# A change to a kernel

A Trainium2 kernel in raw Bass for eight cores. Each change is traced through the code before it is run; then its result is given, and at the end why.

## The inputs

From the reference program:

~~~python
kernel_name = 'mk_seq_preln_d1_jaxref_1024_004a15'
def setup_inputs(seed: int = 0):
    np.random.seed(seed)
    _w = jnp.asarray
    def _L0_attn_setup():
        import jax, jax.numpy as jnp
        import numpy as np
        key = jax.random.key(seed)
        ks = jax.random.split(key, 6)
        B, S, E, N, D = (2, 2048, 1024, 16, 64)
        x = jax.random.normal(ks[0], (B, S, E), dtype=jnp.float32)
        proj_weight = jax.random.normal(ks[1], (E, N, D), dtype=jnp.float32) / jnp.sqrt(float(E))
        attn_weight = jax.random.normal(ks[2], (N, D, D), dtype=jnp.float32) * 0.02
        value_weight = jax.random.normal(ks[3], (N, D, D), dtype=jnp.float32) * 0.02
        lim = 1.0 / np.sqrt(E)
        out_w = jax.random.uniform(ks[4], (E, E), dtype=jnp.float32, minval=-lim, maxval=lim)
        out_b = jax.random.uniform(ks[5], (E,), dtype=jnp.float32, minval=-lim, maxval=lim)
        return {'x': x, 'proj_weight': proj_weight, 'attn_weight': attn_weight, 'value_weight': value_weight, 'out_w': out_w, 'out_b': out_b}
    _L0_attn_in = _L0_attn_setup()
    def _L0_ffn_setup():
        import jax, jax.numpy as jnp
        import numpy as np
        HIDDEN = 1024
        INNER = 4096
        def _weight_quant(w):
            scale = 1.0 / jnp.clip(jnp.mean(jnp.abs(w)), 1e-05)
            wq = jnp.clip(jnp.round(w * scale), -1.0, 1.0) / scale
            return w + jax.lax.stop_gradient(wq - w)
        def _act_quant(x):
            scale = 127.0 / jnp.clip(jnp.max(jnp.abs(x), axis=-1, keepdims=True), 1e-05)
            xq = jnp.clip(jnp.round(x * scale), -128.0, 127.0) / scale
            return x + jax.lax.stop_gradient(xq - x)
        def _bitlinear(x, w):
            return jnp.einsum('bsi,oi->bso', _act_quant(x), _weight_quant(w))
        key = jax.random.key(seed)
        k0, k1, k2, k3 = jax.random.split(key, 4)
        x = jax.random.normal(k0, (4, 2048, HIDDEN), dtype=jnp.float32)
        w_gate = jax.random.normal(k1, (INNER, HIDDEN), dtype=jnp.float32) / np.sqrt(HIDDEN)
        w_up = jax.random.normal(k2, (INNER, HIDDEN), dtype=jnp.float32) / np.sqrt(HIDDEN)
        w_down = jax.random.normal(k3, (HIDDEN, INNER), dtype=jnp.float32) / np.sqrt(INNER)
        return {'x': x, 'w_gate': w_gate, 'w_up': w_up, 'w_down': w_down}
    _L0_ffn_in = _L0_ffn_setup()
    _d = {
        "L0_attn_x": _L0_attn_in["x"],
        "L0_attn_proj_weight": _L0_attn_in["proj_weight"],
        "L0_attn_attn_weight": _L0_attn_in["attn_weight"],
        "L0_attn_value_weight": _L0_attn_in["value_weight"],
        "L0_attn_out_w": _L0_attn_in["out_w"],
        "L0_attn_out_b": _L0_attn_in["out_b"],
        "L0_ffn_w_gate": _L0_ffn_in["w_gate"],
        "L0_ffn_w_up": _L0_ffn_in["w_up"],
        "L0_ffn_w_down": _L0_ffn_in["w_down"],
    }
    _x0 = _d["L0_attn_x"]
    _d["L0_attn_x"] = jax.random.normal(jax.random.fold_in(jax.random.key(seed), 1), (4, 4096, 1024), dtype=_x0.dtype)
    del _x0
    return _d
~~~

## The kernel

This version passes the check below. Parts that the changes do not touch are left out, as marked.

~~~python
import numpy as np
import concourse.bass as bass
import concourse.mybir as mybir
from concourse.bass_utils import run_bass_kernel_spmd
from contextlib import ExitStack
F32 = mybir.dt.float32
BF16 = mybir.dt.bfloat16
F8 = mybir.dt.float8e4
ALU = mybir.AluOpType
AFT = mybir.ActivationFunctionType
AX = mybir.AxisListType
M23 = 1.5 * 2.0**23
S, E = 4096, 1024
SEQ = 2048
INNER = 4096
NP = 8
NB = 8
NT = 32
NRC = 32
NBK = 32
NIT = NBK * NRC
NTT = SEQ // 128
NIB = INNER // 512
NCH = 24
BATCH = []
for _n in range(NBK):
    _it = _n * NRC
    for _k in range(12):
        BATCH.append((_it, 2 if _k % 3 == 2 else 3))
        _it += BATCH[-1][1]
# ... lines 31 to 38 stand in the diff
        JOB_AT[48 * (_p - 1) + 3 * (5 + _k) + 2] = _j
for _k in range(16):
    JOB_AT[48 * 7 + 3 * _k + 2] = ("w", _k // 2, _k % 2)
JOB_NO = {j: i for i, j in enumerate(FIRST + [JOB_AT[t] for t in sorted(JOB_AT)])}
def jobs_before(t):
    return len(FIRST) + sum(1 for u in JOB_AT if u < t)
def stored_before(s):
    return sum(1 for u in range(s) if u % 8 >= 2 and u % 4 == s % 4)
def tile_after(s):
    if s < 0 or s % 2:
# ... lines 49 to 61 stand in the diff
    pw_h = nc.dram_tensor("pw", [E, E], F32, kind="ExternalInput").ap()
    awp_h = nc.dram_tensor("awp", [8 * 128, 64], F32, kind="ExternalInput").ap()
    vwt_h = nc.dram_tensor("vwt", [8 * 128, 64], F32, kind="ExternalInput").ap()
    owT_h = nc.dram_tensor("owT", [E, E], F32, kind="ExternalInput").ap()
    ob_h = nc.dram_tensor("ob", [1, E], F32, kind="ExternalInput").ap()
# ... lines 67 to 69 left out
    id32_h = nc.dram_tensor("id32", [128, 128], F32, kind="ExternalInput").ap()
    idbf_h = nc.dram_tensor("idbf", [128, 128], BF16, kind="ExternalInput").ap()
    msk_h = nc.dram_tensor("msk", [8, 16], F32, kind="ExternalInput").ap()
    y_h = nc.dram_tensor("y", [SEQ, E], F32, kind="ExternalOutput").ap()
    h_d = nc.dram_tensor("h_d", [NP, 128, 2, S], BF16, kind="Internal").ap()
    at_d = nc.dram_tensor("at_d", [NTT, 128, NP, 2, 128], BF16, kind="Internal").ap()
    rc_d = nc.dram_tensor("rc_d", [NBK, 2, 512], F32, kind="Internal").ap()
    wgq_h = nc.dram_tensor("wgq", [128, NIB, 8, 512], F8, kind="Internal").ap()
    wuq_h = nc.dram_tensor("wuq", [128, NIB, 8, 512], F8, kind="Internal").ap()
# ... lines 79 to 88 left out
    sem = lambda n: es.enter_context(nc.semaphore(n))
    def alloc(st, n, s, d):
        return st.enter_context(nc.sbuf_tensor(n, s, d))
    def psum(st, n, d=F32, w=512):
        return st.enter_context(nc.psum_tensor(n, [128, w], d))
    id32 = alloc(es, "id32s", [128, 128], F32)
    idb = alloc(es, "idb", [128, 128], BF16)
    ones32 = alloc(es, "ones32", [128, 128], F32)
# ... lines 97 to 99 left out
    asum = alloc(es, "asum", [128, 48], F32)
    asum3 = alloc(es, "asum3", [128, 3], F32)
    wbar = alloc(es, "wbar", [128, 3], F32)
    sw = alloc(es, "sw", [128, 3], F32)
    m23 = alloc(es, "m23", [128, 2], F32)
    mhp = alloc(es, "mhp", [128, NP, NB], F32)
    mh = alloc(es, "mh", [128, NP], F32)
    mhB = alloc(es, "mhB", [128, 16], F32)
    mx = alloc(es, "mx", [8, 2], F32)
    mrhs = alloc(es, "mrhs", [8, 16], F32)
    mq = alloc(es, "mq", [128, 4], F32)
# ... lines 111 to 118 left out
    raw = alloc(at, "raw", [128, 2, 4096], F32)
    hb = alloc(at, "hb", [128, 2, 2, S], BF16)
    bd = alloc(at, "bd", [128, 4, NP, 128], BF16)
    with ExitStack() as p1:
# ... lines 123 to 128 left out
        pw_hi = alloc(p1, "pw_hi", [128, 8, E], BF16)
        pw_lo = alloc(p1, "pw_lo", [128, 8, E], BF16)
# ... lines 131 to 135 left out
    with ExitStack() as p2:
# ... lines 137 to 149 left out
        ps = [psum(p2, f"ps{i}") for i in range(4)]
# ... lines 151 to 153 left out
    pm = ps[5]
    at.close()
    ff = ExitStack()
    f_wg = alloc(ff, "f_wg", [128, NIB, 8, 512], F8)
    f_wu = alloc(ff, "f_wu", [128, NIB, 8, 512], F8)
    f_gq = alloc(ff, "f_gq", [128, INNER], BF16)
    atl = alloc(ff, "atl", [128, 2, NP, 2, 128], BF16)
    xr = alloc(ff, "xr", [128, 2, E], F32)
    obb = alloc(ff, "obb", [128, E], F32)
    f_xT = alloc(ff, "f_xT", [128, 2, E], BF16)
# ... lines 164 to 166 left out
    f_xq = alloc(ff, "f_xq", [128, E], BF16)
    f_sg = alloc(ff, "f_sg", [128, 2, 512], F32)
# ... lines 169 to 171 left out
    f_sc = alloc(ff, "f_sc", [128, 2, 4], F32)
    f_mx = alloc(ff, "f_mx", [128, 16], F32)
    f_fo = alloc(ff, "f_fo", [128, 2], F32)
    f_gu = alloc(ff, "f_gu", [128, INNER], F32)
    f_wd = alloc(ff, "f_wd", [128, 32, E], F8)
# ... lines 177 to 191 stand in the diff
    t_h = sem("t_h"); a_hh = sem("a_hh"); v_hl = sem("v_hl")
    d_hs = [sem(f"d_hs{i}") for i in range(4)]
    d_raw = [sem("d_raw0"), sem("d_raw1")]; a_wa = sem("a_wa")
    v_as = sem("v_as"); v_mh = sem("v_mh"); t_ms = sem("t_ms"); v_ms = sem("v_ms")
    d_hb = [sem("d_hb0"), sem("d_hb1")]
    d_vt = [sem("d_vt0"), sem("d_vt1")]
    t_s = sem("t_s"); a_e = sem("a_e"); v_wl = sem("v_wl"); t_av = sem("t_av")
    v_sm = sem("v_sm"); t_al = sem("t_al"); v_ae = sem("v_ae"); d_t = sem("d_t"); v_rc = sem("v_rc")
    d_rs = sem("d_rs"); d_rb = sem("d_rb"); v_at = sem("v_at")
    g_ah = sem("g_ah"); d_ah = sem("d_ah")
    a_tq = sem("a_tq"); g_ow = sem("g_ow"); o_wq = sem("o_wq")
    d_ob = sem("d_ob"); d_x = [sem(f"d_x{i}") for i in range(4)]; g_xb = sem("g_xb")
    d_atl = [sem("d_atl0"), sem("d_atl1")]
    f_op = sem("f_op"); f_x1 = sem("f_x1")
    d_wg = [sem(f"d_wg{i}") for i in range(NIB)]
# ... lines 207 to 222 stand in the diff
        return hst[:, s % 4, l, :]
    blk = es.enter_context(nc.Block())
    @blk.sync
    def _(sy):
        def load_x(r):
            if r >= 4:
# ... lines 229 to 240 stand in the diff
        for k, src in ((0, awp_h), (1, vwt_h)):
            sv = src.rearrange("(p t d) e -> t d p e", p=NP, t=2)
            for t in range(2):
                sy.dma_start(out=bdf[64 * t:64 * t + 64, k, :, 64 * t:64 * t + 64],
                             in_=sv[t]).then_inc(d_bd, 16)
        for s in range(-1, 64):
            if tile_after(s + 1) is not None:
                r = tile_after(s + 1)
                if r == 4:
                    load_x(4)
                    load_x(5)
                if r + 2 < NT:
                    load_x(r + 2)
# ... lines 254 to 261 stand in the diff
        def load_hb(p):
            sy.dma_start(out=hb[:, p % 2], in_=h_d[p]).then_inc(d_hb[p % 2], 16)
        def turn_h(p):
            for l in range(2):
                src = hb[:, p, l, :] if p < 2 else h_d[p, :, l, :]
                sy.dma_start_transpose(out=vv[p % 2][:, l], in_=src).then_inc(d_vt[p % 2], 16)
        def load_raw(c):
            if c < 2:
                sy.wait_ge(a_wa, 48)
            elif c < NCH + 2:
                sy.wait_ge(a_tq, c - 1)
            sy.dma_start(out=raw[:, c % 2, :], in_=w_chunk(c)).then_inc(d_raw[c % 2], 16)
        sy.wait_ge(v_hl, 58)
        sy.wait_ge(v_ln, NT)
        turn_h(0)
        load_raw(0)
# ... lines 278 to 283 stand in the diff
                sy.wait_ge(o_wq, 16 * NCH)
                for ib in range(NIB):
                    sy.dma_start(out=f_wg[:, ib], in_=wgq_h[:, ib]).then_inc(d_wg[ib], 16)
            if n == 29:
                sy.wait_ge(t_s, 2 * 128 * 7)
                sy.wait_ge(t_av, 48 * 7)
                for ib in range(4):
                    sy.dma_start(out=f_wu[:, ib], in_=wuq_h[:, ib]).then_inc(d_wu[ib], 16)
                sy.dma_start(out=obb[:], in_=ob_h.partition_broadcast(128)).then_inc(d_ob, 16)
            if n == 30:
                sy.wait_ge(d_ah, 16 * 29)
                for i in range(2):
                    sy.dma_start(out=x_row(i),
                                 in_=x_full[i * 128:(i + 1) * 128, :]).then_inc(d_x[i], 16)
                    sy.dma_start(out=atl[:, i], in_=at_d[i]).then_inc(d_atl[i], 16)
            sy.wait_ge(v_sm, n + 1)
# ... lines 300 to 313 stand in the diff
            sy.dma_start(out=rc_d[n].rearrange("h (q c) -> q h c", c=4),
                         in_=rcp[:].rearrange("q (h c) -> q h c", h=2)
                         ).then_inc(d_rs, 16)
            sy.wait_ge(d_rs, 16 * (n + 1))
# ... lines 318 to 321 left out
            if n % 4 == 3 and (n + 1) // 4 + 1 < NP:
                p = (n + 1) // 4
                sy.wait_ge(t_s, 2 * 128 * p)
                for k in range(4):
                    sy.wait_ge(d_hs[k], 16 * stored_before(64 + k))
                load_hb(p + 1)
                sy.wait_ge(t_av, 48 * p)
# ... lines 329 to 355 stand in the diff
        gp.drain()
        for k in range(2):
            gp.tensor_tensor(bd[:, 2 * k + 1], bdf[:, k], bd[:, 2 * k], ALU.subtract)
        gp.drain().then_inc(g_bd, 1)
        for s in range(64):
# ... lines 361 to 363 left out
            gp.wait_ge(v_hl, s + 1)
# ... lines 365 to 424 left out
    def _(te):
        def transpose_tile(r):
# ... lines 427 to 431 left out
            for c in range(8):
                te.transpose(pth[k][:, c * 128:(c + 1) * 128],
                             lhi[:, k, c * 128:(c + 1) * 128], idb[:])
            for c in range(8):
                mm = te.transpose(ptl[k][:, c * 128:(c + 1) * 128],
# ... lines 437 to 457 stand in the diff
                    mm = te.matmul(out[:], bd[:, al, p, :], h[:, hl, k * 512:(k + 1) * 512],
                                   start=(i == 0), stop=(i == 2))
            elif kind == "w":
                te.wait_ge(g_ow, 2)
                for i, (vl, o) in enumerate(((2, ow_hi), (2, ow_lo), (3, ow_hi))):
                    mm = te.matmul(out[:], bd[:, vl, p, :], o[:, p, k * 512:(k + 1) * 512],
# ... lines 464 to 483 stand in the diff
            b, p = s // 8, s % 8
            if p == 0:
                te.wait_ge(a_ht, 4 * b + 4)
                te.wait_ge(v_lt, 4 * b + 4)
            if s >= 4:
                te.wait_ge(v_hl, s - 3)
# ... lines 490 to 511 stand in the diff
                te.wait_ge(a_e, 2 * (BATCH[t - 1][0] + i) + 2)
            elif i == 2:
                last = t - 1 if t == 0 or BATCH[t - 1][1] == 3 else t - 2
                if t:
                    te.wait_ge(a_e, 2 * BATCH[last][0] + 6)
                if t == 0 or jobs_before(t) > jobs_before(last):
                    te.wait_ge(v_ms, jobs_before(t))
            h, q = hb[:, p % 2], qq[p % 2]
            for j, (hl, ql) in enumerate(((0, 0), (0, 1), (1, 0))):
                for hx in range(2):
                    mm = te.matmul(ps[2 * i + hx][:],
# ... lines 523 to 528 left out
        def value(it, w, vl, first=False, last=False):
            rc, v = it % 32, vv[(it // 128) % 2]
            for g in range(4):
                mm = te.matmul(av[32 * g:32 * g + 32, :], v[:, vl, rc, 32 * g:32 * g + 32],
# ... lines 533 to 535 left out
        def batch(t):
# ... lines 537 to 548 left out
            for i, it in enumerate(its):
                te.wait_ge(v_wl, it + 1)
                mm = value(it, wl[i], 0, last=True)
            if t % 12 == 11:
                mm.then_inc(t_al, 1)
            if t % 12 == 0 and n:
                te.wait_ge(v_sm, n)
            for i, it in enumerate(its):
                for g, w in enumerate((whi[i][0], wl[i][0], whi[i][1], wl[i][1])):
                    mm = te.matmul(psm[32 * g:32 * g + 32, :], onesb[:], w,
                                   start=(it % 32 == 0), stop=(it % 32 == 31),
                                   tile_position=(0, 32 * g))
# ... lines 561 to 566 stand in the diff
                    scores(it)
                if t + 1 in JOB_AT:
                    job(*JOB_AT[t + 1], t=t + 1)
            batch(t)
        def out_proj(i):
            te.wait_ge(d_atl[i % 2], 16 * (i // 2 + 1))
            for eh in range(2):
                if i == 0:
                    te.wait_ge(a_e, 2 * NIT)
                    te.wait_ge(v_ms, len(JOB_NO))
                    te.wait_ge(g_ow, 2)
                else:
                    te.wait_ge(f_x1, 2 * (i - 1) + eh + 1)
                    if i >= 3:
                        te.wait_ge(f_y, 2 * (i - 3) + eh + 1)
                for j, (al, o) in enumerate(((0, ow_hi), (0, ow_lo), (1, ow_hi))):
                    for p in range(NP):
                        mm = te.matmul(pf_d[eh][:], atl[:, i % 2, p, al, :],
# ... lines 585 to 610 stand in the diff
                        te.wait_ge(d_wg[ib], 16)
                    if n >= 2:
                        te.wait_ge(f_si, n - 1)
                    for c in range(8):
                        mm = te.matmul(pf_g[n % 2][:], f_xT[:, i % 2, c * 128:(c + 1) * 128],
                                       f_wg[:, ib, c], start=(c == 0), stop=(c == 7))
                    mm.then_inc(f_g, 1)
                    if i == 0:
                        te.wait_ge(d_wu[ib], 16)
                    if n >= 2:
                        te.wait_ge(f_gud, n - 1)
                    for c in range(8):
# ... lines 623 to 660 stand in the diff
            ac.activation(sd[:, k:k + 1], mv[:, k, 1:2], AFT.Sqrt, bias=eps_t[:, 0:1],
                          scale=1.0).then_inc(a_std, 1)
            ac.wait_ge(v_ln, r + 1)
            if r >= 2:
                ac.wait_ge(t_tr, r - 1)
            ac.copy(lhi[:, k, :], lnt[:, k, :]).then_inc(a_hi, 1)
        def tile_hi(r):
            b, t = r // 4, r % 4
            ac.wait_ge(t_tr, r + 1)
            ac.copy(lnT_hi[:, b % 2, :, t * 128:(t + 1) * 128],
# ... lines 671 to 679 stand in the diff
        for s in range(-1, 64):
            if tile_after(s + 1) is not None:
                std_hi(tile_after(s + 1))
            if s < 0:
                continue
            ac.wait_ge(t_h, s + 1)
            if s % 8 >= 2 and stored_before(s):
                ac.wait_ge(d_hs[s % 4], 16 * stored_before(s))
# ... lines 688 to 693 stand in the diff
                ac.wait_ge(d_raw[c % 2], 16 * (c // 2 + 1))
                buf = raw[:, c % 2, o:o + 2048]
                ac.activation(buf, buf, AFT.Abs, accum_out=asum[:, u:u + 1]).then_inc(a_wa, 1)
        for it in range(NIT):
            p, sc = it // 128, (it // 32) % 4
            for hx in range(2):
                if it % 128 == 0 and hx == 0:
                    ac.wait_ge(v_ms, JOB_NO["mb", p] + 1)
                ac.wait_ge(t_s, 2 * it + hx + 1)
                if it >= 6:
                    ac.wait_ge(t_av, OF[it - 6] + 1)
                ac.activation(w32[:, it % 6, 512 * hx:512 * (hx + 1)],
                              ps[2 * (it - BATCH[OF[it]][0]) + hx][:], AFT.Exp,
                              bias=cb[:, p % 2, 2 * sc + hx:2 * sc + hx + 1],
                              scale=1.0 / 64).then_inc(a_e, 1)
            if it % 4 == 3 and it // 32 < NCH:
# ... lines 710 to 713 left out
                if u < 4:
                    ac.activation(buf, buf, AFT.Identity, bias=m23[:, 0:1],
                                  scale=sw[:, c // 8:c // 8 + 1])
                    if u == 3:
                        ac.drain()
                else:
                    if u == 4 and c:
                        ac.wait_ge(o_wq, 16 * c)
                    ac.activation(qb[:, (u - 4) * 1024:(u - 3) * 1024], buf, AFT.Sign,
                                  bias=m23[:, 1:2], scale=1.0, saturate=False)
                    if u == 7:
                        ac.drain().then_inc(a_tq, 1)
        def std(i):
# ... lines 727 to 761 stand in the diff
        v.memset(m23[:, 0:1], M23)
# ... lines 763 to 770 stand in the diff
            v.bn_stats(bn[:, k, 6:12], xa[:, r % 4, 512:1024])
# ... lines 772 to 777 stand in the diff
            if r >= 2:
                v.wait_ge(a_hi, r - 1)
# ... lines 780 to 785 stand in the diff
            if r >= 2:
                v.wait_ge(t_tr, r - 1)
            v.tensor_tensor(llo[:, k, :], lnt[:, k, :], lhi[:, k, :],
                            ALU.subtract).then_inc(v_lo, 1)
        def tile_lo(r):
            b, t = r // 4, r % 4
# ... lines 792 to 799 stand in the diff
            mk = msk[0:np_, 0:2 * np_].rearrange("q (j t) -> q t j", t=2)
# ... lines 801 to 807 stand in the diff
                hi = ow_hi[:, p, k * 512:(k + 1) * 512]
                v.tensor_copy(hi, bank[:])
                v.drain()
                v.tensor_tensor(ow_lo[:, p, k * 512:(k + 1) * 512], bank[:], hi, ALU.subtract)
            elif kind == "q":
                hi = qq[p % 2][:, 0, k * 512:(k + 1) * 512]
                v.tensor_copy(hi, bank[:])
                v.reduce_max(mq[:, k:k + 1], bank[:], axis=AX.X, apply_absolute_value=True)
                v.drain()
# ... lines 817 to 849 stand in the diff
                v.reduce_max(mhp[:, p, b:b + 1], h_part(s, 0), axis=AX.X,
                             apply_absolute_value=True)
                v.tensor_tensor(h_part(s, 1), ph[s % 4][:], h_part(s, 0),
                                ALU.subtract).then_inc(v_hl, 1)
            if r is not None:
# ... lines 855 to 869 stand in the diff
            v.wait_ge(a_e, 2 * it + 2)
            if it >= 6:
                v.wait_ge(t_av, OF[it - 6] + 1)
            v.tensor_tensor(wlo[:, k, :], w32[:, k, :], w16[:, k, 1::2],
                            ALU.subtract).then_inc(v_wl, 1)
        def sums_out(n):
            v.wait_ge(t_av, 12 * n + 12)
            v.tensor_copy(sums[:], psm[:]).then_inc(v_sm, 1)
# ... lines 878 to 897 left out
        for t in range(NBT):
# ... lines 899 to 903 left out
            if n and bt == 0:
                values_out(n - 1)
            if BATCH[t][1] == 3:
# ... lines 907 to 912 stand in the diff
                normed(n - 1)
        values_out(NBK - 1)
        def x_one(i):
            v.wait_ge(g_xb, i + 1)
            for eh in range(2):
                v.wait_ge(f_op, 2 * i + eh + 1)
                xd = x_row(i)[:, eh * 512:(eh + 1) * 512]
                v.tensor_tensor(xd, xd, pf_d[eh][:], ALU.add).then_inc(f_x1, 1)
            v.drain()
# ... lines 922 to 933 left out
        def quant_rows(i):
            k = i % 2
            v.wait_ge(f_std, i + 1)
            v.reciprocal(f_c[:, 2:3], f_c[:, 0:1])
            v.drain()
            v.tensor_scalar(f_c[:, 3:4], f_c[:, 1:2], f_c[:, 2:3], 1e-5, ALU.mult, ALU.max)
            v.drain()
            v.tensor_scalar(f_sc[:, k, 0:1], f_c[:, 3:4], wbar[:, 0:1], 1.0 / 127,
                            ALU.mult, ALU.mult)
            v.tensor_scalar(f_sc[:, k, 1:2], f_c[:, 3:4], wbar[:, 1:2], 1.0 / 127,
                            ALU.mult, ALU.mult)
            v.reciprocal(f_c[:, 4:5], f_c[:, 3:4])
            v.drain()
            v.tensor_scalar(f_c[:, 5:6], f_c[:, 4:5], f_c[:, 2:3], 127.0, ALU.mult, ALU.mult)
            v.drain()
# ... lines 949 to 955 stand in the diff
                v.wait_ge(f_dn, 2 * j + eh + 1)
                xd = x_row(j)[:, eh * 512:(eh + 1) * 512]
                v.scalar_tensor_tensor(xd, pf_d[eh][:], f_fo[:, j % 2:j % 2 + 1], xd,
                                       ALU.mult, ALU.add).then_inc(f_y, 1)
        sums_out(NBK - 1)
# ... lines 961 to 968 stand in the diff
            if i + 1 < NTT:
                x_one(i + 1)
            for ib in range(NIB):
                n = i * NIB + ib
                gu = f_gu[:, ib * 512:(ib + 1) * 512]
                v.wait_ge(f_u, n + 1)
                v.wait_ge(f_si, n + 1)
                v.tensor_tensor(gu, f_sg[:, n % 2, :], pf_u[n % 2][:],
                                ALU.mult).then_inc(f_gud, 1)
# ... lines 978 to 993 left out
            v.drain()
            v.tensor_scalar(f_mx[:, 11:12], f_mx[:, 10:11], f_sc[:, k, 1:2], 127.0,
                            ALU.mult, ALU.mult)
            v.drain()
            for c in range(4):
                gc = f_gu[:, c * 1024:(c + 1) * 1024]
# ... lines 1000 to 1006 stand in the diff
        result(NTT - 1)
    es.close()
    return nc
def kernel(L0_attn_x, L0_attn_proj_weight, L0_attn_attn_weight,
# ... lines 1011 to 1026 left out
    id32 = np.eye(128, dtype=np.float32)
# ... lines 1028 to 1034 left out
        in_maps.append(dict(x_full=xr, pw=pw, awp=aw, vwt=vw, owT=owT, ob=ob,
                            wgT=wgT, wuT=wuT, wdT=wdT, id32=id32, idbf=idbf, msk=msk))
# ... lines 1037 to 1042 left out
~~~

## The check

Each version is built for the chip and then run in the instruction-level simulator with its race detector on. The run must end, and the outputs must be finite and agree with the reference within bounds. A version can fail by a data race, a semaphore race, a deadlock, NaN or inf, wrong values, a read of memory that it has not written, or a refusal by the build. The simulator fills memory that was never written with NaN and refuses most reads of bytes that still belong to an earlier tile.

## Change 1, to the kernel above

~~~diff
--- before.py
+++ after.py
@@ -31,8 +31,8 @@
 NBT = len(BATCH)
 OF = [t for t, (_, _m) in enumerate(BATCH) for _i in range(_m)]
 FIRST = ([("q", 0, k) for k in range(4)] +
-         [("ws",), ("mht",), ("mhb",), ("mt", 0), ("mb", 0)])
-JOB_AT = {}
+         [("mht", 0), ("mhb", 0), ("mt", 0), ("ws",), ("mb", 0)])
+JOB_AT = {2: ("mht", 1), 5: ("mhb", 1)}
 for _p in range(1, NP):
     _jobs = [("q", _p, k) for k in range(4)] + [("mt", _p), ("mb", _p)]
     for _k, _j in enumerate(_jobs):
@@ -49,13 +49,6 @@
         return None
     r = 4 * (s // 8 + 1) + (s % 8) // 2
     return r if r < NT else None
-TR_NO = {("x", 0): 0}
-for _i in range(NTT + 1):
-    if _i + 1 < NTT:
-        TR_NO["x", _i + 1] = len(TR_NO)
-    if _i >= 1:
-        for _c in range(4):
-            TR_NO["g", _i - 1, _c] = len(TR_NO)
 def build_program():
     nc = bass.Bass("TRN2", target_bir_lowering=False)
     x_full = nc.dram_tensor("x_full", [S, E], F32, kind="ExternalInput").ap()
@@ -177,15 +170,18 @@
     f_gT = alloc(ff, "f_gT", [128, INNER], BF16)
     pf_g = [psum(ff, f"pf_g{i}") for i in range(2)]
     pf_u = [psum(ff, f"pf_u{i}") for i in range(2)]
-    pf_t = [psum(ff, f"pf_t{i}", BF16, 1024) for i in range(2)]
+    pf_x = [psum(ff, f"pf_x{i}") for i in range(2)]
     pf_d = [psum(ff, f"pf_d{i}") for i in range(2)]
     ff.close()
+    f_gT2 = f_wg.bitcast(BF16)[:, 0:2].rearrange("q b c n -> q (b c n)")
+    def g_rows(j):
+        return f_gT2 if j == NTT - 1 else f_gT
     def x_row(i):
         return (xr if i % 4 < 2 else xr2)[:, i % 2, :]
-    d_c = sem("d_c"); v_c = sem("v_c"); d_bd = sem("d_bd"); g_bd0 = sem("g_bd0")
+    d_id = sem("d_id"); d_c = sem("d_c"); v_c = sem("v_c"); d_bd = sem("d_bd"); g_bd0 = sem("g_bd0")
     g_bd = sem("g_bd")
     d_xa = [sem(f"d_xa{i}") for i in range(4)]
-    d_pw = [sem(f"d_pw{i}") for i in range(8)]
+    d_pw = [sem(f"d_pw{i}") for i in range(16)]
     a_pw = sem("a_pw"); g_pw = sem("g_pw")
     v_var = sem("v_var"); a_std = sem("a_std"); v_ln = sem("v_ln"); a_hi = sem("a_hi")
     v_lo = sem("v_lo"); t_tr = sem("t_tr"); a_ht = sem("a_ht"); v_lt = sem("v_lt")
@@ -207,16 +203,13 @@
     d_wu = [sem(f"d_wu{i}") for i in range(NIB)]
     d_wd = [sem(f"d_wd{i}") for i in range(4)]
     f_var = sem("f_var"); f_std = sem("f_std"); f_xqd = sem("f_xqd")
-    f_tr = sem("f_tr"); f_te = sem("f_te")
+    d_xt = sem("d_xt"); d_gt = [sem(f"d_gt{i}") for i in range(4)]
     f_g = sem("f_g"); f_si = sem("f_si"); f_u = sem("f_u"); f_gud = sem("f_gud")
     f_gqd = sem("f_gqd"); f_dn = sem("f_dn"); f_y = sem("f_y")
     d_y = [sem(f"d_y{i}") for i in range(4)]
     job_bank = {("q", 0, k): ps[k] for k in range(4)}
-    pm_before, last = {}, None
-    for j in JOB_NO:
-        if j not in job_bank:
-            pm_before[j] = last
-            last = j
+    job_bank.update({("mht", 0): ps[0], ("mhb", 0): ps[1], ("mt", 0): ps[2], ("ws",): ps[0],
+                     ("mb", 0): ps[3]})
     def h_part(s, l):
         if s % 8 < 2:
             return hb[:, s % 8, l, (s // 8) * 512:(s // 8 + 1) * 512]
@@ -229,12 +222,13 @@
                 sy.wait_ge(v_ln, r - 3)
             sy.dma_start(out=xa[:, r % 4, :],
                          in_=x_full[r * 128:(r + 1) * 128, :]).then_inc(d_xa[r % 4], 16)
-        sy.dma_start(out=idb[:], in_=idbf_h).then_inc(d_c, 16)
-        for k in range(8):
-            if k % 2 == 0:
-                load_x(k // 2)
-            sy.dma_start(out=raw[:, k // 4, (k % 4) * E:(k % 4 + 1) * E],
-                         in_=pw_h[k * 128:(k + 1) * 128, :]).then_inc(d_pw[k], 16)
+        sy.dma_start(out=idb[:], in_=idbf_h).then_inc(d_id, 16)
+        for r in range(4):
+            load_x(r)
+        for o in (0, 512):
+            for k in range(8):
+                sy.dma_start(out=raw[:, k // 4, (k % 4) * E + o:(k % 4) * E + o + 512],
+                             in_=pw_h[k * 128:(k + 1) * 128, o:o + 512]).then_inc(d_pw[k + o // 64], 16)
         sy.dma_start(out=id32[:], in_=id32_h).then_inc(d_c, 16)
         sy.dma_start(out=msk[:], in_=msk_h).then_inc(d_c, 16)
         sy.wait_ge(g_bd0, 1)
@@ -254,8 +248,8 @@
             if s >= 8 and s % 2 == 0 and (s - 8) // 2 < NCH:
                 c = (s - 8) // 2
                 if c < 2:
-                    sy.wait_ge(a_pw, 8)
-                    sy.wait_ge(g_pw, 8)
+                    sy.wait_ge(a_pw, 16)
+                    sy.wait_ge(g_pw, 16)
                 else:
                     sy.wait_ge(a_wa, 2 * c - 2)
                 sy.dma_start(out=raw[:, c % 2, :], in_=w_chunk(c)).then_inc(d_raw[c % 2], 16)
@@ -278,6 +272,22 @@
         load_raw(1)
         sy.wait_ge(t_h, 64)
         turn_h(1)
+        def turn_x(i):
+            sy.wait_ge(f_xqd, i + 1)
+            if i >= 2:
+                sy.wait_ge(f_u, (i - 1) * NIB)
+            sy.dma_start_transpose(out=f_xT[:, i % 2, :].rearrange("q (c n) -> q c n", n=128),
+                                   in_=f_xq[:]).then_inc(d_xt, 16)
+        def turn_g(j):
+            if j == NTT - 1:
+                sy.wait_ge(f_g, NTT * NIB)
+            elif j:
+                sy.wait_ge(f_dn, 2 * j)
+            for c in range(4):
+                o = slice(c * 1024, (c + 1) * 1024)
+                sy.wait_ge(f_gqd, 4 * j + c + 1)
+                sy.dma_start_transpose(out=g_rows(j)[:, o].rearrange("q (c n) -> q c n", n=128),
+                                       in_=f_gq[:, o]).then_inc(d_gt[c], 16)
         for n in range(NBK):
             if n == 28:
                 sy.wait_ge(g_ow, 2)
@@ -300,14 +310,6 @@
             for g in range(4):
                 sy.dma_start(out=t16[:, 4 * g:4 * g + 4],
                              in_=sums[32 * g:32 * g + 1, :]).then_inc(d_t, 16)
-            if n == NBK - 1:
-                sy.wait_ge(t_s, 2 * NIT)
-                for ib in range(4, NIB):
-                    sy.dma_start(out=f_wu[:, ib], in_=wuq_h[:, ib]).then_inc(d_wu[ib], 16)
-                sy.wait_ge(t_av, NBT)
-                for i in range(2, 4):
-                    sy.dma_start(out=x_row(i),
-                                 in_=x_full[i * 128:(i + 1) * 128, :]).then_inc(d_x[i], 16)
             sy.wait_ge(v_rc, n + 1)
             if n:
                 sy.wait_ge(v_at, n)
@@ -329,27 +331,41 @@
                 turn_h(p + 1)
             if n + 2 < NCH + 2:
                 load_raw(n + 2)
+        for ib in range(4, NIB):
+            sy.dma_start(out=f_wu[:, ib], in_=wuq_h[:, ib]).then_inc(d_wu[ib], 16)
+        for i in range(2, 4):
+            sy.dma_start(out=x_row(i),
+                         in_=x_full[i * 128:(i + 1) * 128, :]).then_inc(d_x[i], 16)
+        turn_x(0)
         sy.wait_ge(g_ah, NBK)
         sy.wait_ge(d_ah, 16 * NBK)
         for k in range(4):
             sy.dma_start(out=f_wd[:, 8 * k:8 * (k + 1)],
                          in_=wdq_h[:, 8 * k:8 * (k + 1)]).then_inc(d_wd[k], 16)
-        for i in range(2, NTT):
-            if i >= 4:
-                sy.wait_ge(d_y[i % 4], 16 * (i // 4))
-                sy.dma_start(out=x_row(i),
-                             in_=x_full[i * 128:(i + 1) * 128, :]).then_inc(d_x[i % 4], 16)
-            sy.wait_ge(f_op, 2 * (i - 1))
-            sy.dma_start(out=atl[:, i % 2], in_=at_d[i]).then_inc(d_atl[i % 2], 16)
+        for i in range(NTT):
+            if i >= 1:
+                turn_g(i - 1)
+            if i + 2 < NTT:
+                sy.wait_ge(f_op, 2 * (i + 1))
+                sy.dma_start(out=atl[:, i % 2], in_=at_d[i + 2]).then_inc(d_atl[i % 2], 16)
+            if i + 1 < NTT:
+                turn_x(i + 1)
+            if 4 <= i + 2 < NTT:
+                sy.wait_ge(d_y[(i + 2) % 4], 16 * ((i + 2) // 4))
+                sy.dma_start(out=x_row(i + 2),
+                             in_=x_full[(i + 2) * 128:(i + 3) * 128, :]
+                             ).then_inc(d_x[(i + 2) % 4], 16)
+        turn_g(NTT - 1)
     @blk.gpsimd
     def _(gp):
         gp.memset(bdf[:], 0.0)
         gp.drain().then_inc(g_bd0, 1)
-        for k in range(8):
-            src = raw[:, k // 4, (k % 4) * E:(k % 4 + 1) * E]
-            gp.wait_ge(a_pw, k + 1)
-            gp.tensor_tensor(pw_lo[:, k, :], src, pw_hi[:, k, :],
-                             ALU.subtract).then_inc(g_pw, 1)
+        for u in range(16):
+            k, o = u % 8, (u // 8) * 512
+            gp.wait_ge(a_pw, u + 1)
+            gp.tensor_tensor(pw_lo[:, k, o:o + 512],
+                             raw[:, k // 4, (k % 4) * E + o:(k % 4) * E + o + 512],
+                             pw_hi[:, k, o:o + 512], ALU.subtract).then_inc(g_pw, 1)
         gp.wait_ge(d_bd, 64)
         for k in range(2):
             gp.tensor_copy(bd[:, 2 * k], bdf[:, k])
@@ -437,21 +453,20 @@
                                   llo[:, k, c * 128:(c + 1) * 128], idb[:])
             mm.then_inc(t_tr, 1)
         def job(kind, p=0, k=0, t=None):
-            j = (kind, p, k)[:{"q": 3, "w": 3, "mt": 2, "mb": 2}.get(kind, 1)]
+            j = (kind, p, k)[:{"ws": 1, "q": 3, "w": 3}.get(kind, 2)]
             if t is not None:
                 te.wait_ge(a_e, 2 * BATCH[t][0])
-            elif j not in job_bank:
-                if pm_before[j] is not None:
-                    te.wait_ge(v_ms, JOB_NO[pm_before[j]] + 1)
             elif kind == "q":
                 te.wait_ge(a_ht, NT)
                 te.wait_ge(v_lt, NT)
+            elif kind != "ws":
+                te.wait_ge(v_ms, JOB_NO[j])
             out = job_bank.get(j, pm)
             h = hb[:, p % 2]
             if kind == "q":
                 if p == 0:
                     te.wait_ge(g_bd, 1)
-                    te.wait_ge(v_hl, 57)
+                    te.wait_ge(v_hl, 25)
                 elif k == 0 and p >= 2:
                     te.wait_ge(d_hb[p % 2], 16 * (p // 2))
                 for i, (al, hl) in enumerate(((0, 0), (0, 1), (1, 0))):
@@ -464,20 +479,20 @@
                                    start=(i == 0), stop=(i == 2))
             elif kind == "mt":
                 te.wait_ge(v_ms, JOB_NO["q", p, 3] + 1)
-                mm = te.transpose(pm[0:4, 0:128], mq[:], id32[:])
+                mm = te.transpose(out[0:4, 0:128], mq[:], id32[:])
             elif kind == "mb":
-                mm = te.matmul(pm[:, 0:8], ones32[0:4, :], mrhs[0:4, 0:8],
+                mm = te.matmul(out[:, 0:8], ones32[0:4, :], mrhs[0:4, 0:8],
                                start=True, stop=True)
             elif kind == "ws":
                 te.wait_ge(v_as, 1)
-                mm = te.matmul(pm[:, 0:3], ones32[:], asum3[:], start=True, stop=True)
+                mm = te.matmul(out[:, 0:3], ones32[:], asum3[:], start=True, stop=True)
             elif kind == "mht":
-                te.wait_ge(v_mh, 1)
-                mm = te.transpose(pm[0:8, 0:128], mh[:], id32[:])
+                te.wait_ge(v_mh, p + 1)
+                mm = te.transpose(out[0:8, 0:128], mh[:], id32[:])
             else:
-                mm = te.matmul(pm[:, 0:16], ones32[0:8, :], mrhs[:], start=True, stop=True)
+                mm = te.matmul(out[:, 0:16], ones32[0:8, :], mrhs[:], start=True, stop=True)
             mm.then_inc(t_ms, 1)
-        te.wait_ge(d_c, 48)
+        te.wait_ge(d_id, 16)
         for r in range(4):
             transpose_tile(r)
         for s in range(64):
@@ -490,22 +505,33 @@
             for j, (w, l) in enumerate(((pw_hi, lnT_hi), (pw_hi, lnT_lo), (pw_lo, lnT_hi))):
                 for c in range(8):
                     if s == 0 and j == 0:
+                        te.wait_ge(a_pw, c + 1)
+                    if s == 0 and j == 2:
                         te.wait_ge(g_pw, c + 1)
+                    if s == 4 and j == 0 and c == 0:
+                        te.wait_ge(g_pw, 16)
                     mm = te.matmul(ph[s % 4][:], w[:, c, p * 128:(p + 1) * 128],
                                    l[:, b % 2, c, :], start=(j == 0 and c == 0),
                                    stop=(j == 2 and c == 7))
             mm.then_inc(t_h, 1)
             if tile_after(s) is not None:
                 transpose_tile(tile_after(s))
-            if 57 <= s < 61:
-                job("q", 0, s - 57)
-        te.wait_ge(v_hl, 64)
-        for j in FIRST[4:]:
-            job(*j)
+            if 55 <= s < 59:
+                job("q", 0, s - 55)
+            elif s == 59:
+                te.wait_ge(d_c, 32)
+                job("mht", 0)
+            elif s == 60:
+                job("mhb", 0)
+            elif s == 61:
+                job("mt", 0)
+                job("ws")
+            elif s == 62:
+                job("mb", 0)
         def scores(it):
             p, sc, rc = it // 128, (it // 32) % 4, it % 32
             if it % 128 == 0:
-                te.wait_ge(v_ms, JOB_NO["q", p, 3] + 1)
+                te.wait_ge(v_ms, JOB_NO["q", p, 3] + 1 if p else JOB_NO["mb", 0] + 1)
             t = OF[it]
             i = it - BATCH[t][0]
             if t and i < 2:
@@ -561,6 +587,7 @@
             mm.then_inc(t_av, 1)
         for it in range(3):
             scores(it)
+        te.wait_ge(v_hl, 64)
         for t in range(NBT):
             if t + 1 < NBT:
                 for it in range(BATCH[t + 1][0], sum(BATCH[t + 1])):
@@ -585,26 +612,12 @@
                                        o[:, p, eh * 512:(eh + 1) * 512],
                                        start=(j == 0 and p == 0), stop=(j == 2 and p == 7))
                 mm.then_inc(f_op, 1)
-        def x_transpose(i):
-            k = TR_NO["x", i]
-            te.wait_ge(f_xqd, i + 1)
-            if k >= 2:
-                te.wait_ge(f_te, k - 1)
-            else:
-                te.wait_ge(v_sm, NBK)
-                te.wait_ge(v_at, NBK)
-            for c in range(8):
-                mm = te.transpose(pf_t[k % 2][:, c * 128:(c + 1) * 128],
-                                  f_xq[:, c * 128:(c + 1) * 128], idb[:])
-            mm.then_inc(f_tr, 1)
         out_proj(0)
         for i in range(NTT + 1):
             if i + 1 < NTT:
                 out_proj(i + 1)
-            if i == 0:
-                x_transpose(0)
             if i < NTT:
-                te.wait_ge(f_te, TR_NO["x", i] + 1)
+                te.wait_ge(d_xt, 16 * (i + 1))
                 for ib in range(NIB):
                     n = i * NIB + ib
                     if i == 0:
@@ -623,38 +636,28 @@
                         mm = te.matmul(pf_u[n % 2][:], f_xT[:, i % 2, c * 128:(c + 1) * 128],
                                        f_wu[:, ib, c], start=(c == 0), stop=(c == 7))
                     mm.then_inc(f_u, 1)
-            if i + 1 < NTT:
-                x_transpose(i + 1)
             if i >= 1:
                 j = i - 1
-                for c in range(4):
-                    k = TR_NO["g", j, c]
-                    te.wait_ge(f_gqd, 4 * j + c + 1)
-                    te.wait_ge(f_te, k - 1)
-                    for ic in range(8):
-                        o = c * 1024 + ic * 128
-                        mm = te.transpose(pf_t[k % 2][:, ic * 128:(ic + 1) * 128],
-                                          f_gq[:, o:o + 128], idb[:])
-                    mm.then_inc(f_tr, 1)
                 for eh in range(2):
                     te.wait_ge(f_x1, 2 * min(j + 2, NTT - 1) + eh + 1)
                     if j:
                         te.wait_ge(f_y, 2 * (j - 1) + eh + 1)
                     for ic in range(32):
                         if eh == 0 and ic % 8 == 0:
-                            te.wait_ge(f_te, TR_NO["g", j, ic // 8] + 1)
+                            te.wait_ge(d_gt[ic // 8], 16 * (j + 1))
                             if j == 0:
                                 te.wait_ge(d_wd[ic // 8], 16)
-                        mm = te.matmul(pf_d[eh][:], f_gT[:, ic * 128:(ic + 1) * 128],
+                        mm = te.matmul(pf_d[eh][:], g_rows(j)[:, ic * 128:(ic + 1) * 128],
                                        f_wd[:, ic, eh * 512:(eh + 1) * 512],
                                        start=(ic == 0), stop=(ic == 31))
                     mm.then_inc(f_dn, 1)
     @blk.scalar
     def _(ac):
-        def split_pw(k):
-            ac.wait_ge(d_pw[k], 16)
-            ac.copy(pw_hi[:, k, :], raw[:, k // 4, (k % 4) * E:(k % 4 + 1) * E]
-                    ).then_inc(a_pw, 1)
+        def split_pw(u):
+            k, o = u % 8, (u // 8) * 512
+            ac.wait_ge(d_pw[u], 16)
+            ac.copy(pw_hi[:, k, o:o + 512],
+                    raw[:, k // 4, (k % 4) * E + o:(k % 4) * E + o + 512]).then_inc(a_pw, 1)
         def std_hi(r):
             k = r % 2
             ac.wait_ge(v_var, r + 1)
@@ -671,9 +674,10 @@
                     pth[r % 2][:].rearrange("q (c n) -> q c n", n=128)).then_inc(a_ht, 1)
         ac.wait_ge(v_c, 1)
         for r in range(4):
-            split_pw(2 * r)
-            split_pw(2 * r + 1)
             std_hi(r)
+            if r >= 2:
+                for u in range(4 * r - 8, 4 * r - 4):
+                    split_pw(u)
             if r:
                 tile_hi(r - 1)
         tile_hi(3)
@@ -688,6 +692,9 @@
             ac.copy(h_part(s, 0), ph[s % 4][:]).then_inc(a_hh, 1)
             if tile_after(s) is not None:
                 tile_hi(tile_after(s))
+            if s < 2:
+                for u in range(4 * s + 8, 4 * s + 12):
+                    split_pw(u)
             if 12 <= s < 60:
                 u = s - 12
                 c, o = u // 2, (u % 2) * 2048
@@ -727,35 +734,17 @@
             ac.wait_ge(f_var, i + 1)
             ac.activation(f_c[:, 0:1], f_mv[:, 1:2], AFT.Sqrt, bias=eps_t[:, 0:1],
                           scale=1.0).then_inc(f_std, 1)
-        def x_evac(i):
-            k = TR_NO["x", i]
-            ac.wait_ge(f_tr, k + 1)
-            if i >= 2:
-                ac.wait_ge(f_u, (i - 1) * NIB)
-            ac.copy(f_xT[:, i % 2, :], pf_t[k % 2][:]).then_inc(f_te, 1)
         std(0)
-        x_evac(0)
-        for i in range(NTT + 1):
-            if i < NTT:
-                for ib in range(NIB):
-                    n = i * NIB + ib
-                    ac.wait_ge(f_g, n + 1)
-                    if n >= 2:
-                        ac.wait_ge(f_gud, n - 1)
-                    ac.activation(f_sg[:, n % 2, :], pf_g[n % 2][:], AFT.Silu,
-                                  scale=f_sc[:, i % 2, 0:1]).then_inc(f_si, 1)
-                    if ib == 1 and i + 1 < NTT:
-                        std(i + 1)
-            if i + 1 < NTT:
-                x_evac(i + 1)
-            if i >= 1:
-                j = i - 1
-                for c in range(4):
-                    k = TR_NO["g", j, c]
-                    ac.wait_ge(f_tr, k + 1)
-                    if j:
-                        ac.wait_ge(f_dn, 2 * j)
-                    ac.copy(f_gT[:, c * 1024:(c + 1) * 1024], pf_t[k % 2][:]).then_inc(f_te, 1)
+        for i in range(NTT):
+            for ib in range(NIB):
+                n = i * NIB + ib
+                ac.wait_ge(f_g, n + 1)
+                if n >= 2:
+                    ac.wait_ge(f_gud, n - 1)
+                ac.activation(f_sg[:, n % 2, :], pf_g[n % 2][:], AFT.Silu,
+                              scale=f_sc[:, i % 2, 0:1]).then_inc(f_si, 1)
+                if ib == 1 and i + 1 < NTT:
+                    std(i + 1)
     @blk.vector
     def _(v):
         v.memset(eps_t[:], 1e-5)
@@ -763,8 +752,9 @@
         v.memset(m23[:, 1:2], -M23)
         v.memset(onesb[:], 1.0)
         v.memset(ones32[:], 1.0)
+        v.memset(mhp[:], 0.0)
         v.drain().then_inc(v_c, 1)
-        def norm(r):
+        def moments(r):
             k = r % 2
             v.wait_ge(d_xa[r % 4], 16 * (r // 4 + 1))
             v.bn_stats(bn[:, k, 0:6], xa[:, r % 4, 0:512])
@@ -772,6 +762,8 @@
             v.drain()
             v.bn_aggr(mv[:, k, :], bn[:, k, :])
             v.drain().then_inc(v_var, 1)
+        def norm(r):
+            k = r % 2
             v.wait_ge(a_std, r + 1)
             v.reciprocal(rs[:, k:k + 1], sd[:, k:k + 1])
             v.drain()
@@ -780,6 +772,10 @@
             v.tensor_scalar(lnt[:, k, :], xa[:, r % 4, :], mv[:, k, 0:1], rs[:, k:k + 1],
                             ALU.subtract, ALU.mult)
             v.drain().then_inc(v_ln, 1)
+        def max_h():
+            v.drain()
+            v.reduce_max(mh[:], mhp[:], axis=AX.X)
+            v.drain().then_inc(v_mh, 1)
         def norm_lo(r):
             k = r % 2
             v.wait_ge(a_hi, r + 1)
@@ -792,8 +788,8 @@
             v.wait_ge(t_tr, r + 1)
             v.tensor_copy(lnT_lo[:, b % 2, :, t * 128:(t + 1) * 128],
                           ptl[r % 2][:].rearrange("q (c n) -> q c n", n=128)).then_inc(v_lt, 1)
-        def maxima(np_):
-            v.reduce_max(mx[0:np_, :], pm[0:np_, 0:128].rearrange("q (t d) -> q t d", t=2),
+        def maxima(np_, bank):
+            v.reduce_max(mx[0:np_, :], bank[0:np_, 0:128].rearrange("q (t d) -> q t d", t=2),
                          axis=AX.X)
             v.drain()
             mr = mrhs[0:np_, 0:2 * np_].rearrange("q (j t) -> q t j", t=2)
@@ -801,7 +797,7 @@
             for t in range(2):
                 v.tensor_scalar(mr[:, t, :], mk[:, t, :], mx[0:np_, t:t + 1], None, ALU.mult)
         def job(kind, p=0, k=0, t=None):
-            j = (kind, p, k)[:{"q": 3, "w": 3, "mt": 2, "mb": 2}.get(kind, 1)]
+            j = (kind, p, k)[:{"ws": 1, "q": 3, "w": 3}.get(kind, 2)]
             v.wait_ge(t_ms, JOB_NO[j] + 1)
             bank = job_bank.get(j, pm)
             if kind == "w":
@@ -817,33 +813,51 @@
                 v.tensor_tensor(qq[p % 2][:, 1, k * 512:(k + 1) * 512], bank[:], hi,
                                 ALU.subtract)
             elif kind == "mt":
-                maxima(4)
+                maxima(4, bank)
             elif kind == "mb":
-                src = pm[:, 0:8].rearrange("q (j t) -> q t j", t=2)
+                src = bank[:, 0:8].rearrange("q (j t) -> q t j", t=2)
                 to = cb[:, p % 2, :].rearrange("q (j t) -> q t j", t=2)
                 for t in range(2):
                     v.tensor_scalar(to[:, t, :], src[:, t, :],
                                     mhB[:, 2 * p + t:2 * p + t + 1], None, ALU.mult)
             elif kind == "ws":
-                v.tensor_scalar(wbar[:], pm[:, 0:3], 1.0 / (E * INNER), 1e-5,
+                v.tensor_scalar(wbar[:], bank[:, 0:3], 1.0 / (E * INNER), 1e-5,
                                 ALU.mult, ALU.max)
                 v.drain()
                 v.reciprocal(sw[:], wbar[:])
             elif kind == "mht":
-                maxima(8)
+                maxima(8, bank)
             else:
-                v.tensor_scalar(mhB[:], pm[:, 0:16], -1.01, None, ALU.mult)
+                v.tensor_scalar(mhB[:], bank[:, 0:16], -1.01, None, ALU.mult)
             v.drain().then_inc(v_ms, 1)
+        moments(0)
+        norm(0)
         for r in range(4):
-            norm(r)
+            if r < 3:
+                moments(r + 1)
             norm_lo(r)
+            if r < 3:
+                norm(r + 1)
             if r:
                 tile_lo(r - 1)
         tile_lo(3)
         for s in range(-1, 64):
             r = tile_after(s + 1)
             if r is not None:
+                moments(r)
                 norm(r)
+            if s == 60:
+                job("mht", 0)
+            elif s == 61:
+                v.wait_ge(a_wa, 48)
+                v.reduce_sum(asum3[:], asum[:].rearrange("q (m c) -> q m c", m=3), axis=AX.X)
+                v.drain().then_inc(v_as, 1)
+                job("mhb", 0)
+            elif s == 62:
+                job("mt", 0)
+                job("ws")
+            elif s == 63:
+                job("mb", 0)
             if s >= 0:
                 b, p = s // 8, s % 8
                 v.wait_ge(a_hh, s + 1)
@@ -855,15 +869,10 @@
                 norm_lo(r)
             if tile_after(s) is not None:
                 tile_lo(tile_after(s))
-            if 58 <= s < 62:
-                job("q", 0, s - 58)
-        v.wait_ge(a_wa, 48)
-        v.reduce_sum(asum3[:], asum[:].rearrange("q (m c) -> q m c", m=3), axis=AX.X)
-        v.drain().then_inc(v_as, 1)
-        v.reduce_max(mh[:], mhp[:], axis=AX.X)
-        v.drain().then_inc(v_mh, 1)
-        for j in FIRST[4:]:
-            job(*j)
+            if 56 <= s < 60:
+                job("q", 0, s - 56)
+            if s == 59:
+                max_h()
         w16 = w32.bitcast(BF16)
         def low(it):
             k = it % 6
@@ -907,6 +916,8 @@
                 low(BATCH[t][0] + 2)
             if n and bt == 0:
                 sums_out(n - 1)
+            if t == 0:
+                max_h()
             if n and bt == 3:
                 recips(n - 1)
             if n and bt == 5:
@@ -949,7 +960,7 @@
             v.tensor_scalar(f_d[:], f_d[:], f_c[:, 5:6], M23, ALU.mult, ALU.add)
             v.drain()
             if i:
-                v.wait_ge(f_tr, TR_NO["x", i - 1] + 1)
+                v.wait_ge(d_xt, 16 * i)
             v.tensor_scalar(f_xq[:], f_d[:], -M23, None, ALU.add).then_inc(f_xqd, 1)
         def result(j):
             for eh in range(2):
@@ -961,8 +972,8 @@
         recips(NBK - 1)
         x_one(0)
         stats(0)
+        quant_rows(0)
         normed(NBK - 1)
-        quant_rows(0)
         for i in range(NTT):
             if i >= 2:
                 result(i - 2)
@@ -1000,7 +1011,7 @@
                 v.tensor_scalar(gc, gc, f_mx[:, 11:12], M23, ALU.mult, ALU.add)
                 v.drain()
                 if i:
-                    v.wait_ge(f_tr, TR_NO["g", i - 1, c] + 1)
+                    v.wait_ge(d_gt[c], 16 * i)
                 v.tensor_scalar(f_gq[:, c * 1024:(c + 1) * 1024], gc, -M23, None,
                                 ALU.add).then_inc(f_gqd, 1)
         result(NTT - 2)
~~~

### Trace

1. The diff in order.
- `FIRST` becomes q0-3, mht 0, mhb 0, mt 0, ws, mb 0, and `JOB_AT` gains 2 and 5.
- `TR_NO` goes. `pf_t` becomes `pf_x`. `f_gT2` aliases `f_wg`. `d_id`, `d_xt`, `d_gt` and 16 `d_pw` are added.
- `job_bank` puts the later FIRST jobs in `ps[0..3]`.
- Sync: half-row `pw` loads, `turn_x`, `turn_g`, moved tail loads.
- GpSimd: 16 half subtractions.
- TensorE: `d_id` wait, jobs at s = 55..62, `v_hl` 64 moved behind the first scores, FFN transposes removed.
- ScalarE: `split_pw` in halves, evacuations removed.
- VectorE: `moments`, `max_h`, jobs at s = 56..63, `d_xt`/`d_gt` waits.

2. Job numbers. FIRST gives q 0..3, mht 4, mhb 5, mt 6, ws 7, mb 8. `JOB_AT` otherwise starts at 48·0 + 15 + 2 = 17, so 2 and 5 are free, and both have t % 3 == 2, a batch of two. Batch 3's third score finds `last` = 1 and `jobs_before(3)` = 10 > 9, so it waits for `v_ms` 10 before reusing `pm`. Closed.

3. Half-row `pw`: u = k + o/64 gives 0..15, and the same index serves load, copy and subtraction. ScalarE splits u 0..3 at r = 2, 4..7 at r = 3, 8..11 at s = 0 and 12..15 at s = 1. At s = 0, p = 0, TensorE needs columns 0..127 of every chunk, from u 0..7: `a_pw` c+1 and `g_pw` c+1 cover them. At s = 4 columns 512 on are first read, behind `g_pw` 16, which implies `a_pw` 16. ScalarE reaches u 12..15 after `t_h` 2, which does not need them. The raw reuse waits for 16 of each. Closed.

4. Constants. `idb` is on `d_id`, waited at 16; `id32` and `msk` make `d_c` 32, waited before mht. VectorE reads `msk` only after `t_ms` 5. Closed.

5. Does q at s = 55 read finished data? It reads `hb[:, 0]`, blocks 0..3, from s = 0, 8, 16, 24, so `v_hl` 25 covers it. The last tile is r = 31, at s = 54, and the job waits for `a_ht` and `v_lt` of 32. VectorE reaches `v_lt` 32 at its own s = 54, with no need of anything later. This also shows that `ps[0..3]` lie on the `pth`/`ptl` banks: they are written while `ph` is in use.

6. Jobs in the tail. VectorE at s = 59 runs q3, then `max_h`; `mhp[:, 0, 7]` came at s = 56, and the rest is memset. TensorE at s = 59 runs mht behind `v_ms` 4 and `v_mh` 1. VectorE s = 60 takes mht; TensorE s = 60 issues mhb; VectorE s = 61 gives `v_as` and takes mhb; TensorE s = 61 issues mt (`v_ms` 6) and ws; VectorE s = 62 takes both; TensorE s = 62 issues mb (`v_ms` 8); VectorE s = 63 takes mb. No cycle. `mrhs` and `ps[0]` reuse are ordered by these waits. The incomplete maxima serve only p = 0; mht 1 and mhb 1 recompute `mhB` before mb 1.

7. The moved `te.wait_ge(v_hl, 64)`. Before, it stood ahead of every use of `pm` and of all scores. Now `scores(0..2)` precede it, writing `ps[0]`..`ps[5]`. Does anything else order them after the last readers of `ph`? `scores(0)` waits for `JOB_NO["mb", 0] + 1` = 9; it = 2 waits for `v_ms` 9 again. No `a_e` wait applies at t = 0. The q operand and `hb` (last block s = 56) are ready.

8. Where does `ps[5]` lie? The psum declarations at 131-135 and 151-153 are left out, but printed waits fix them. From step 5, `ps[0..3]` and `pth`/`ptl` share four banks, so `ph` has the other four, with `ps[4]`, `ps[5]`, `av`, `psm`. The old FFN layout is `pf_g`, `pf_u`, `pf_t`, `pf_d` in order. The first `pf_t` writer waited for `v_sm` and `v_at`, which cover the readers of `psm` and `av`; the first `pf_d` writer waits for `a_e` and all `v_ms`, the readers of score banks and `pm`, and not for `v_sm`. As that version passes, `pf_t` covers `av`/`psm` (banks 4, 5) and `pf_d` covers `ps[4]`/`ps[5]` (6, 7). So `ps[5]` is bank 7, where `ph[3]` falls.

9. Run s = 63. TensorE issues 24 matmuls into `ph[3]`, increments `t_h` to 64 and goes to `scores(0)`. ScalarE waits for `t_h` 64 and copies `ph[3]`. VectorE at s = 63 first runs `job("mb", 0)`, raising `v_ms` to 9, which needs only `t_ms` 9 from TensorE's s = 62. Only afterwards does it take `a_hh` 64 and run `v.tensor_tensor(h_part(s, 1), ph[s % 4][:], ...)`. So `v_ms` 9 precedes both reads of `ph[3]`. `scores(2)`, hx = 1, may write bank 7 with neither `a_hh` 64 nor `v_hl` 64 waited for. `ph[2]`, s = 62, is safe: its read precedes mb in VectorE's order. The Trainium skill's PSUM page says that a TensorE write beside another engine's read of one bank and quadrant is a collision, not arbitrated. About fourteen matmuls separate the two, but that is time, not an order.

10. The FFN. `f_xq` rewrite waits for `d_xt` 16·i, and TensorE for 16·(i+1); one transfer is in flight at a time. `d_gt[c]` behaves likewise. `turn_x(i)` waits for `f_u` (i−1)·8 before reusing the `f_xT` slot, and `turn_g(j)` for `f_dn` 2j. The last g goes to `f_wg` blocks 0..1 (2·8·512 bytes = 4096 bf16) after `f_g` 256. All transposes share the sync queue, one stream. TensorE's out_proj(i+1) precedes `f_u` of i, and `turn_g(i−1)` needs only `f_gqd` of i−1: no cycle. The `f_wu` tail loads follow the last `v_rc`, hence all `t_s`.

11. Weighing. The transposes and reordered jobs close. What remains is bank 7: scores for it = 2 overwrite `ph[3]` unordered with the last ScalarE and VectorE reads. The bank placement is inferred from waits, with the declarations unseen. The forecast is that the race detector reports this pair.

Verdict before the run: it fails with a data race (chance of passing: 20 in 100).

### Result

The version failed with a data race.

~~~text
PsumBankConflict: PSUM bank conflict (core 0): Activation READ(ph3) and the earlier PE WRITE(ps5) both use PSUM bank 7, partitions 0-31, and nothing orders them: the earlier instruction is PE instruction #2083 and engine Activation is only synchronized with PE instructions through #2065.
Prior Instruction I-3746 :  PE Matmult out=[dt.float32@ps5_set:[[512, 128], [1, 512]]] in=[dt.bfloat16@qq0_set+262144:[[4096, 64], [1, 512]], dt.bfloat16@hb_set+1052928:[[16384, 64], [1, 128]]] start_tensor_calc=False stop_tensor_calc=True tile_size=(64, 128) tile_position=(64, 0)  update:S[t_s]++1
Current Instruction I-34557 : ACT TensorCopy out=[dt.bfloat16@hst_set+3072:[[4096, 128], [1, 512]]] in=[dt.float32@ph3_set:[[512, 128], [1, 512]]]  update:S[a_hh]++1
~~~

## Trying a fix

Step 9 found it: in bank 7, ps5 written by PE #2083, the eighteenth matmul after #2065, is `scores(2)` with hx = 1; I-34557 is the s = 63 read of ph3. The moved `te.wait_ge(v_hl, 64)` comes too late; only it = 2 needs it earlier.

~~~diff
--- before.py
+++ after.py
@@ -587,6 +587,7 @@
             mm.then_inc(t_av, 1)
         for it in range(3):
+            if it == 2:
+                te.wait_ge(v_hl, 64)
             scores(it)
-        te.wait_ge(v_hl, 64)
         for t in range(NBT):
             if t + 1 < NBT:
~~~

`v_hl` 64 follows VectorE's read of `ph[3]`, which itself waited for `a_hh` 64, so both readers precede `ps[5]`. It needs only `t_h` 64 and `t_ms` 9, both issued before the scores, so no cycle arises. Scores 0 and 1 stay early, in `ps[0..3]`. The remaining risk is in the unreached tail: `quant_rows(0)` and `turn_x(0)` now precede `normed(NBK - 1)`, and the overlaid buffers' declarations are partly left out. Chance of passing: 66 in 100.

The patched version passed the check.

The patched version passed; it was not run on a chip. The patch cures the fault and keeps scores 0 and 1 early. It gives up a little: the wait also holds the `ps[4]` writes. No second place to mend shows.

"It needs only `t_h` 64 and `t_ms` 9" is false: `a_hh` 64 also waits for `d_hs[3]` 240. `turn_x(0)` is not put before `normed(NBK - 1)`; they sit on different engines.

## Why change 1 failed

The rule, from the Trainium skill's PSUM page: a TensorE write and another engine's access to one bank and quadrant must be ordered. Before the change, `te.wait_ge(v_hl, 64)` stood ahead of the `FIRST[4:]` jobs and of every score.

A run on the chip could go wrong: the page gives error 1004 and wrong data for such an overlap. Whether the two overlap on a given run is not run.

The trace in hindsight. The forecast was right, and by the true cause. Step 9 decided it, with step 8's inferred layout, which rested on left-out declarations; the message confirms bank 7 for `ph3` and `ps5`, but no other bank.

Step 9, "So `v_ms` 9 precedes both reads of `ph[3]`": false of ScalarE's copy. VectorE raises `v_ms` 9 before its own read, but nothing orders that against the copy, which waits for `t_h` 64. The lack of order is what makes the fault.

Step 10, "after `f_g` 256": false. `NTT * NIB` is 16·8 = 128.

Step 10, "`turn_g(i−1)` needs only `f_gqd` of i−1": false. It also waits for `f_dn` 2·(i−1), or for `f_g` 128 at the last tile; neither closes a cycle.

Step 6, "`mhp[:, 0, 7]` came at s = 56, and the rest is memset": false. After s = 59, 60 of the 64 columns hold real maxima; only p = 4..7 at b = 7 are still zero.

The patched version passes with the change's FFN transposes and job order as they were, so the check settles those doubts for the simulator; on a chip they are not run.

To carry over. When a wait moves past the first writes of a reused PSUM bank, check that a remaining wait follows the last access of every other engine to that bank and quadrant: here VectorE raised `v_ms` 9 before its last `ph[3]` read.
